# A change to a kernel

A Trainium2 kernel in raw Bass. Each change is traced through the code before it is run; then its result is given, and at the end why.

## The kernel

This version passes the check below. Parts that the changes do not touch are left out, as marked.

~~~python
import math
from contextlib import ExitStack
import concourse.bass as bass
from concourse import mybir
ALU = mybir.AluOpType
ACT = mybir.ActivationFunctionType
F32 = mybir.dt.float32
BF16 = mybir.dt.bfloat16
I32 = mybir.dt.int32
AX = mybir.AxisListType.X
P = 128
D = 128
BATCH, SEQ = 4, 1024
TOK = BATCH * SEQ
TILES = TOK // P
TPB = SEQ // P
# ... lines 17 to 19 left out
BANK = 512
class Kit:
    def __init__(self, nc, stack, shared=None):
        self.nc, self.stack = nc, stack
        self.shared = shared
    def sb(self, name, shape, dt=F32):
        return self.stack.enter_context(self.nc.sbuf_tensor(name, shape, dt))
    def ps(self, name, shape):
        return self.stack.enter_context(self.nc.psum_tensor(name, shape, F32))
    def sem(self, name):
        return self.nc.alloc_semaphore(name)
def counter(engine, sem, base=0):
    count = [0]
    def link(ins):
        count[0] += 1
        ins.then_inc(sem, 1)
        engine.wait_ge(sem, base + count[0])
    link.count = count
    return link
def over(ap, n):
    return ap.unsqueeze(len(ap.shape)).to_broadcast(list(ap.shape) + [n])
def over_mid(ap, n):
    return ap.unsqueeze(1).to_broadcast([ap.shape[0], n, ap.shape[1]])
def layer_norm(nc, tag, X, XN, XT, ident, gain=None, shift=None):
    GROUP = 8
    STEPS = TILES // GROUP
# ... lines 46 to 53 left out
        turned_ps = k.ps(f"{tag}_turned_ps", [P, 2, GROUP, P])
# ... lines 55 to 60 left out
        turned = k.sem(f"{tag}_turned")
        copied = k.sem(f"{tag}_copied")
        block = stack.enter_context(nc.Block())
# ... lines 64 to 101 left out
            def _(pe):
                for s in range(STEPS):
                    pe.wait_ge(normed, s + 1)
                    if s >= 2:
                        pe.wait_ge(copied, s - 1)
                    for t in range(GROUP):
                        last = pe.transpose(turned_ps[:, s % 2, t, :], XN[:, GROUP * s + t, :], ident)
                    last.then_inc(turned, 1)
# ... lines 110 to 118 left out
        kk = Kit(nc, stack)
# ... lines 120 to 128 left out
        v_ps = kk.ps(f"{tag}_v_ps", [P, 2, 4, D])
        projected = kk.sem(f"{tag}_projected")
# ... lines 131 to 137 left out
        v_out = kk.sem(f"{tag}_v_out")
        block = stack.enter_context(nc.Block())
        UNITS = 2 * CH
# ... lines 141 to 202 left out
        def _(sp):
            for u in range(UNITS):
                c, w = divmod(u, 2)
                sp.wait_ge(part3, u + 1)
                sp.dma_start(parts_dram[w].rearrange("s f t -> f s t")[:, :, c * CHUNK:(c + 1) * CHUNK],
                             parts[:, u % 2, :, :]).then_inc(stored[u % 2], 16)
            for b in range(2):
                sp.wait_ge(stored[b], 16 * CH)
# ... lines 211 to 224 left out
            def _(dve):
                link = counter(dve, step_done)
                link(dve.tensor_reduce(longest[:, :], longest2[:, :, :], AX, ALU.max))
                dve.tensor_tensor(square[:, :], longest[:, 0:1], longest[:, 1:2], ALU.mult).then_inc(square_done, 1)
                dve.wait_ge(row_done, 1)
                dve.tensor_reduce(top[:, :], row_ps[:, :], AX, ALU.max).then_inc(top_done, 1)
                dve.wait_ge(top_done, 1)
                dve.tensor_scalar(wide[:, :], top[:, :], SAFE_SCORE ** 2, None, ALU.is_gt)
            @block.tensor
            def _(pe):
                pe.wait_ge(square_done, 1)
                pe.matmul(row_ps[:, :], square[:, :], ident[0:HEADS, 0:HEADS], start=True, stop=True).then_inc(row_done, 1)
def attend(nc, tag, V, parts_dram, tables, op, out_all, ident):
    QT = TPB
    UNITS = QT * GH
# ... lines 240 to 247 left out
        table = tables["buffer"]
# ... lines 249 to 267 left out
        negated = k.sem(f"{tag}_negated")
        exped = k.sem(f"{tag}_exped")
        turned = k.sem(f"{tag}_turned")
# ... lines 271 to 277 left out
        block = stack.enter_context(nc.Block())
# ... lines 279 to 463 left out
    UNITS = JT * GH
    NG = (HEADS // GH) * BATCH
    SLOTS = 3
# ... lines 467 to 482 left out
        block = stack.enter_context(nc.Block())
# ... lines 484 to 621 left out
        inv = k.sb(f"{tag}_inv", [P, TILES, HEADS])
        t_ps = k.ps(f"{tag}_t_ps", [P, 4, NH, P])
        turned = k.sem(f"{tag}_turned")
        inverted = k.sem(f"{tag}_inverted")
        normed = k.sem(f"{tag}_normed")
        block = stack.enter_context(nc.Block())
        @block.tensor
        def _(pe):
            for t in range(TILES):
                b, qt = divmod(t, TPB)
                if t >= 4:
                    pe.wait_ge(normed, t - 3)
                for hg in range(NH):
                    last = pe.transpose(t_ps[:, t % 4, hg, :], out_t[:, hg * BATCH + b, qt * P:(qt + 1) * P], ident)
                last.then_inc(turned, 1)
        @block.vector
        def _(dve):
            for t in range(TILES):
                heads = t_ps[:, t % 4, :, :].rearrange("p g (h e) -> p (g h) e", e=VW)
                dve.wait_ge(turned, t + 1)
                dve.reciprocal(inv[:, t, :], heads[:, :, HD]).then_inc(inverted, 1)
                dve.wait_ge(inverted, t + 1)
                dve.tensor_tensor(out_all[:, t, :].rearrange("p (h e) -> p h e", e=HD), heads[:, :, 0:HD],
                                  over(inv[:, t, :], HD), ALU.mult).then_inc(normed, 1)
def project_out(nc, tag, out_all, w_out, b_out, X, ident):
    with ExitStack() as stack:
# ... lines 648 to 650 left out
        y_ps = k.ps(f"{tag}_y_ps", [P, 2, 4, D])
        turned = k.sem(f"{tag}_turned")
        copied = k.sem(f"{tag}_copied")
        projected = k.sem(f"{tag}_projected")
        biased = k.sem(f"{tag}_biased")
        added = k.sem(f"{tag}_added")
        block = stack.enter_context(nc.Block())
        STEPS = TILES // 4
        @block.tensor
        def _(pe):
            def turn(s):
                if s >= 2:
                    pe.wait_ge(copied, s - 1)
                for t in range(4):
                    last = pe.transpose(t_ps[:, s % 2, t, :], out_all[:, 4 * s + t, :], ident)
                last.then_inc(turned, 1)
            turn(0)
            for s in range(STEPS):
# ... lines 669 to 673 left out
                for t in range(4):
                    last = pe.matmul(y_ps[:, s % 2, t, :], out_t[:, s % 2, t, :], w_out, start=True, stop=True)
                last.then_inc(projected, 1)
        @block.scalar
        def _(act):
            for s in range(STEPS):
                act.wait_ge(turned, s + 1)
                if s >= 2:
                    act.wait_ge(projected, s - 1)
                act.copy(out_t[:, s % 2, :, :], t_ps[:, s % 2, :, :]).then_inc(copied, 1)
        @block.vector
        def _(dve):
            for s in range(STEPS):
                x = X[:, 4 * s:4 * s + 4, :]
                dve.tensor_tensor(x, x, over_mid(b_out, 4), ALU.add).then_inc(biased, 1)
                dve.wait_ge(projected, s + 1)
                dve.wait_ge(biased, s + 1)
                dve.tensor_tensor(x, x, y_ps[:, s % 2, :, :], ALU.add).then_inc(added, 1)
# ... lines 692 to 701 left out
        def _(pool):
            pool.iota(whole[:, :], pattern=[[1, WIN]], base=-(SEQ - P), channel_multiplier=-1).then_inc(counted, 1)
        @block.vector
        def _(dve):
            dve.wait_ge(counted, 1)
            dve.tensor_copy(distance[:, :], whole[:, :]).then_inc(made, 1)
        @block.scalar
        def _(act):
            act.wait_ge(made, 1)
            act.activation(distance[:, :], distance[:, :], ACT.Abs).then_inc(made, 1)
def attention_layer(nc, tag, X, w, ident, parts_dram, head_of, attend_all):
    with ExitStack() as stack:
        k = Kit(nc, stack)
        XN = k.sb(f"{tag}_XN", [P, TILES, D])
        V = k.sb(f"{tag}_V", [P, TILES, D])
        longest2 = k.sb(f"{tag}_longest2", [HEADS, 2, TOK // CHUNK])
        wide = k.sb(f"{tag}_wide", [1, 1], I32)
        with ExitStack() as inner:
            XT = Kit(nc, inner).sb(f"{tag}_XT", [P, TOK])
# ... lines 721 to 732 left out
def alibi_attention(nc, tag, X, w, ident, parts_dram, head_of):
    def attend_all(wide, V, out):
        with ExitStack() as stack:
# ... lines 736 to 743 left out
                def _(dve):
                    for h, s in enumerate(alibi_slopes()):
                        dve.memset(slopes[:, h:h + 1], -s)
# ... lines 747 to 751 left out
            def general():
                with ExitStack() as inner:
                    table = Kit(nc, inner).sb(f"{tag}_table", [P, GH, WIN])
# ... lines 755 to 758 left out
def decay_attention(nc, tag, X, w, ident, parts_dram, head_of):
    def attend_all(wide, V, out):
        with ExitStack() as stack:
            k2 = Kit(nc, stack)
            table = k2.sb(f"{tag}_table", [P, 1, WIN])
# ... lines 764 to 770 left out
                    def _(act):
                        act.activation(rate[:, :], w["decay"], ACT.Abs).then_inc(rate_set, 1)
                        act.wait_ge(rate_set, 1)
                        act.mul(rate[:, :], rate[:, :], -1.0).then_inc(rate_set, 1)
                        act.wait_ge(rate_set, 2)
                        act.activation(table[:, 0, :], table[:, 0, :], ACT.Exp, scale=rate[:, 0:1])
# ... lines 777 to 785 left out
def centred_attention(nc, tag, X, ident, parts_dram, shift_dram, head_of):
    with ExitStack() as stack:
        k = Kit(nc, stack)
        XN = k.sb(f"{tag}_XN", [P, TILES, D])
        with ExitStack() as inner:
            XT = Kit(nc, inner).sb(f"{tag}_XT", [P, TOK])
# ... lines 792 to 798 left out
            def _(dve):
                dve.tensor_tensor(X[:, :, :], X[:, :, :], XN[:, :, :], ALU.add)
# ... lines 801 to 823 left out
        block = stack.enter_context(nc.Block())
# ... lines 825 to 847 left out
        def _(pe):
            for n in range(TOK // BANK):
                pe.wait_ge(squared, n // (SEQ // BANK) + 1)
                pe.matmul(norm_ps[:, n * BANK:(n + 1) * BANK], head_of, squares[:, n * BANK:(n + 1) * BANK],
                          start=True, stop=True).then_inc(norm2_done, 1)
# ... lines 853 to 866 left out
        def _(sp):
            for b, c in enumerate(cut):
                sp.wait_ge(part3, b + 1)
                sp.dma_start(parts_dram[0].rearrange("s f t -> f s t")[:, :, c], parts[:, :, c]).then_inc(stored, 16)
            for b, c in enumerate(cut):
                sp.wait_ge(shift_done, b + 1)
                sp.dma_start(shift_dram[:, c], shift[:, c]).then_inc(stored, 16)
            sp.wait_ge(stored, 16 * 2 * BATCH)
# ... lines 875 to 879 left out
GATES = GROUPS + EXPERTS
# ... lines 881 to 883 left out
def route(nc, tag, Z, ZT, combine, w, ident):
    GROUP = 8
    STEPS = TILES // GROUP
    with ExitStack() as stack:
# ... lines 888 to 904 left out
        turned_ps = k.ps(f"{tag}_turned_ps", [P, 2, GROUP, P])
# ... lines 906 to 911 left out
        turned = k.sem(f"{tag}_turned")
        copied = k.sem(f"{tag}_copied")
# ... lines 914 to 916 left out
        block = stack.enter_context(nc.Block())
        cut = [slice(GROUP * s, GROUP * (s + 1)) for s in range(STEPS)]
        @block.scalar
        def _(act):
            for s, c in enumerate(cut):
                act.activation(scratch[:, c, :], Z[:, c, :], ACT.Square).then_inc(squared, 1)
            for s, c in enumerate(cut):
                act.wait_ge(ms_ready, s + 1)
                act.activation(std[:, c], ms[:, c], ACT.Sqrt, bias=eps[:, 0:1],
                               scale=1.0 / D).then_inc(std_ready, 1)
            for s in range(STEPS):
                act.wait_ge(turned, s + 1)
                act.activation(ZT[:, GROUP * P * s:GROUP * P * (s + 1)],
                               turned_ps[:, s % 2, :, :].rearrange("p t q -> p (t q)"), ACT.Copy,
                               scale=w["norm"]).then_inc(copied, 1)
# ... lines 932 to 934 left out
        def _(pe):
            for s in range(STEPS):
# ... lines 937 to 939 left out
                for t in range(GROUP):
                    last = pe.transpose(turned_ps[:, s % 2, t, :], scratch[:, GROUP * s + t, :], ident)
                last.then_inc(turned, 1)
            for s in range(STEPS):
                pe.wait_ge(copied, s + 1)
                for t in range(GROUP * s, GROUP * (s + 1)):
                    last = pe.matmul(gate_ps[:, t * GATES:(t + 1) * GATES], ZT[:, t * P:(t + 1) * P], w["gates"],
                                     start=True, stop=True)
            last.then_inc(gated, 1)
        @block.vector
        def _(dve):
            link = counter(dve, step_done)
            link(dve.memset(eps[:], RMS_EPS))
            for s, c in enumerate(cut):
                dve.wait_ge(squared, s + 1)
                dve.tensor_reduce(ms[:, c], scratch[:, c, :], AX, ALU.add).then_inc(ms_ready, 1)
            for s, c in enumerate(cut):
                dve.wait_ge(std_ready, s + 1)
                link(dve.reciprocal(rstd[:, c], std[:, c]))
                dve.tensor_tensor(scratch[:, c, :], Z[:, c, :], over(rstd[:, c], D), ALU.mult).then_inc(normed, 1)
# ... lines 960 to 967 left out
            dve.tensor_tensor(fine, fine, over(top[:, :, 1:], PER_GROUP), ALU.subtract).then_inc(shifted, 1)
# ... lines 969 to 994 left out
            link(dve.tensor_tensor(rank[:, :, :], rank[:, :, :], best[:, :, :], ALU.mult))
            link(dve.tensor_tensor(second[:, :, :], fine[:, :, :, 1], fine[:, :, :, 0], ALU.is_gt))
            out = combine[:, :, :].rearrange("p t (g e) -> p t g e", e=PER_GROUP)
            link(dve.tensor_tensor(out[:, :, :, 1], rank[:, :, :], second[:, :, :], ALU.mult))
            link(dve.tensor_tensor(out[:, :, :, 0], rank[:, :, :], out[:, :, :, 1], ALU.subtract))
def experts(nc, tag, Z, ZT, combine, w):
    CT = CHUNK // P
    UP_BANKS = 4
    with ExitStack() as stack:
        k = Kit(nc, stack)
        hidden = k.sb(f"{tag}_hidden", [P, FT, CHUNK])
        weighted = k.sb(f"{tag}_weighted", [P, EXPERTS, D])
        mixed = k.sb(f"{tag}_mixed", [P, D])
        up_ps = k.ps(f"{tag}_up_ps", [P, UP_BANKS, BANK])
        down_ps = k.ps(f"{tag}_down_ps", [P, 2, EXPERTS, D])
# ... lines 1010 to 1015 left out
        block = stack.enter_context(nc.Block())
        @block.tensor
        def _(pe):
            with pe.Fori(0, TOK // CHUNK) as c:
                for f in range(FT):
                    if f >= UP_BANKS:
                        pe.wait_ge(silu_done, c * FT + (f - UP_BANKS + 1))
                    pe.matmul(up_ps[:, f % UP_BANKS, :], w["w1"][:, f * P:(f + 1) * P],
                              ZT[:, bass.ds(c * CHUNK, CHUNK)], start=True, stop=True).then_inc(up_done, 1)
                pe.wait_ge(silu_done, c * FT + FT)
                for t in range(CT):
                    pe.wait_ge(down_out, c * CT + (t + 1))
                    for e in range(EXPERTS):
                        for h in range(HALVES):
                            last = pe.matmul(down_ps[:, t % 2, e, :],
# ... lines 1031 to 1033 left out
                    last.then_inc(down_done, 1)
        @block.scalar
        def _(act):
            with act.Fori(0, TOK // CHUNK) as c:
                for f in range(FT):
                    act.wait_ge(up_done, c * FT + (f + 1))
                    act.activation(hidden[:, f, :], up_ps[:, f % UP_BANKS, :], ACT.Silu).then_inc(silu_done, 1)
        @block.vector
        def _(dve):
            dve.sem_inc(down_out, 2)
            with dve.Fori(0, TOK // CHUNK) as c:
                for t in range(CT):
                    n = c * CT + t
                    dve.wait_ge(down_done, n + 1)
                    gate = combine[:, bass.ds(n, 1), :].rearrange("p o e -> p (o e)")
                    dve.tensor_tensor(weighted[:, :, :], down_ps[:, t % 2, :, :], over(gate, D),
                                      ALU.mult).then_inc(down_out, 1)
                    dve.wait_ge(down_out, n + 3)
                    dve.tensor_reduce(mixed[:, :], weighted[:, :, :].rearrange("p e d -> p d e"), AX,
                                      ALU.add).then_inc(summed, 1)
                    dve.wait_ge(summed, n + 1)
                    z = Z[:, bass.ds(n, 1), :].rearrange("p o d -> p (o d)")
                    dve.tensor_tensor(z, z, mixed[:, :], ALU.add).then_inc(z_added, 1)
                    dve.wait_ge(z_added, n + 1)
def moe_ffn(nc, tag, X, w, ident):
    with ExitStack() as stack:
        k = Kit(nc, stack)
        Z = k.sb(f"{tag}_Z", [P, TILES, D])
        ZT = k.sb(f"{tag}_ZT", [P, TOK])
        combine = k.sb(f"{tag}_combine", [P, TILES, EXPERTS])
        layer_norm(nc, f"{tag}_ln", X, Z, None, ident)
        for loop in range(LOOPS):
            route(nc, f"{tag}_route{loop}", Z, ZT, combine, w, ident)
            experts(nc, f"{tag}_experts{loop}", Z, ZT, combine, w)
        with nc.Block() as block:
            @block.vector
            def _(dve):
                dve.tensor_tensor(X[:, :, :], X[:, :, :], Z[:, :, :], ALU.add)
STEPS = BATCH
FH, FD = 16, 64
FW = FH * FD
def fast_weights(nc, tag, X, w, ident):
    with ExitStack() as stack:
        k = Kit(nc, stack)
# ... lines 1078 to 1257 stand in the diff
    with ExitStack() as stack:
        k = Kit(nc, stack)
        XN = k.sb(f"{tag}_XN", [P, TILES, D])
        XT = k.sb(f"{tag}_XT", [P, TOK])
        layer_norm(nc, f"{tag}_ln", X, XN, XT, ident)
        small = k.sb(f"{tag}_small", [P, TILES, LE + LR])
        top = k.sb(f"{tag}_top", [P, TILES])
        gates = k.sb(f"{tag}_gates", [P, TILES, LE], BF16)
        outer = k.sb(f"{tag}_outer", [P, TILES, LE * LR])
        outer_t = k.sb(f"{tag}_outer_t", [LE * LR, 2, 4, P])
        small_ps = k.ps(f"{tag}_small_ps", [P, TILES, LE + LR])
        t_ps = k.ps(f"{tag}_t_ps", [LE * LR, 2, 4, P])
        y_ps = k.ps(f"{tag}_y_ps", [P, 2, 4, D])
        small_done = k.sem(f"{tag}_small_done")
        step_done = k.sem(f"{tag}_step_done")
        shifted = k.sem(f"{tag}_shifted")
        exped = k.sem(f"{tag}_exped")
        outer_done = k.sem(f"{tag}_outer_done")
        turned = k.sem(f"{tag}_turned")
        copied = k.sem(f"{tag}_copied")
        projected = k.sem(f"{tag}_projected")
        added = k.sem(f"{tag}_added")
        block = stack.enter_context(nc.Block())
        LSTEPS = TILES // 4
        @block.tensor
        def _(pe):
            for t in range(TILES):
                last = pe.matmul(small_ps[:, t, :], XT[:, t * P:(t + 1) * P], w["lora"][:, D:D + LE + LR],
                                 start=True, stop=True)
            last.then_inc(small_done, 1)
            def turn(s):
                if s >= 2:
                    pe.wait_ge(copied, s - 1)
                for t in range(4):
                    last = pe.transpose(t_ps[:, s % 2, t, :], outer[:, 4 * s + t, :], ident)
                last.then_inc(turned, 1)
            pe.wait_ge(outer_done, 1)
            turn(0)
            for s in range(LSTEPS):
                if s + 1 < LSTEPS:
                    turn(s + 1)
                pe.wait_ge(copied, s + 1)
                if s >= 2:
                    pe.wait_ge(added, s - 1)
                for t in range(4):
                    tile = 4 * s + t
                    pe.matmul(y_ps[:, s % 2, t, :], XT[:, tile * P:(tile + 1) * P], w["lora"][:, 0:D],
                              start=True, stop=False)
                    last = pe.matmul(y_ps[:, s % 2, t, :], outer_t[:, s % 2, t, :], w["lora_b"],
                                     start=False, stop=True)
                last.then_inc(projected, 1)
        @block.scalar
        def _(act):
            act.wait_ge(shifted, 1)
            act.activation(small[:, :, 0:LE], small[:, :, 0:LE], ACT.Exp).then_inc(exped, 1)
            for s in range(LSTEPS):
                act.wait_ge(turned, s + 1)
                if s >= 2:
                    act.wait_ge(projected, s - 1)
                act.copy(outer_t[:, s % 2, :, :], t_ps[:, s % 2, :, :]).then_inc(copied, 1)
        @block.vector
        def _(dve):
            link = counter(dve, step_done)
            dve.wait_ge(small_done, 1)
            logits, mid = small[:, :, 0:LE], small[:, :, LE:]
            link(dve.tensor_tensor(logits, small_ps[:, :, 0:LE], over_mid(w["router_b"], TILES), ALU.add))
            link(dve.tensor_scalar(mid, small_ps[:, :, LE:], LORA_SCALE, None, ALU.mult))
            link(dve.tensor_reduce(top[:, :], logits, AX, ALU.max))
            dve.tensor_tensor(logits, logits, over(top[:, :], LE), ALU.subtract).then_inc(shifted, 1)
            dve.wait_ge(exped, 1)
            link(dve.tensor_reduce(top[:, :], logits, AX, ALU.add))
            link(dve.reciprocal(top[:, :], top[:, :]))
            link(dve.tensor_tensor(gates[:, :, :], logits, over(top[:, :], LE), ALU.mult))
            dve.tensor_tensor(outer[:, :, :].rearrange("p t (e r) -> p t e r", r=LR), over(gates[:, :, :], LR),
                              mid.unsqueeze(2).to_broadcast([P, TILES, LE, LR]), ALU.mult).then_inc(outer_done, 1)
            for s in range(LSTEPS):
                x = X[:, 4 * s:4 * s + 4, :]
                link(dve.tensor_tensor(x, x, over_mid(w["base_b"], 4), ALU.add))
                dve.wait_ge(projected, s + 1)
                dve.tensor_tensor(x, x, y_ps[:, s % 2, :, :], ALU.add).then_inc(added, 1)
WEIGHTS = {
    "a": {"qkv": [P, 3 * D], "out": [P, D], "b_qk": [P, 2], "b_v": [D], "b_out": [D]},
# ... lines 1340 to 1344 left out
def load(nc, tag, k, dram, names):
# ... lines 1346 to 1349 left out
    with nc.Block() as block:
        @block.sync
        def _(sp):
            for n, shape in names.items():
                src = dram[f"{tag[0]}_{n}"]
                if len(shape) == 1:
                    src = src.partition_broadcast(P)
                dst = tiles[n][:, :, :] if len(shape) == 3 else tiles[n][:, :]
                sp.dma_start(dst, src).then_inc(loaded, 16)
            sp.wait_ge(loaded, 16 * len(names))
    return {n: (t[:, :, :] if len(names[n]) == 3 else t[:, :]) for n, t in tiles.items()}
def build(nc, t, out, stages=8, first=0):
    with ExitStack() as stack:
        k = Kit(nc, stack)
        X = k.sb("X", [P, TILES, D])
        ident = k.sb("ident", [P, P])
        parts_dram = nc.dram_tensor("qk_parts", [2, 3, D, TOK], BF16, kind="Internal").ap()
# ... lines 1367 to 1372 left out
            def _(sp):
                sp.dma_start(X[:, :, :], x_dram).then_inc(read, 16)
                sp.wait_ge(read, 16)
            @block.gpsimd
            def _(pool):
                pool.memset(ident[:, :], 0.0).then_inc(ident_set, 1)
                pool.wait_ge(ident_set, 1)
                pool.affine_select(out=ident[:, :], in_=ident[:, :], compare_op=ALU.not_equal, fill=1.0,
                                   base=0, pattern=[[-1, P]], channel_multiplier=1).then_inc(ident_set, 1)
# ... lines 1382 to 1403 left out
                        def _(dve):
                            dve.memset(before[:, :, :], 0.0).then_inc(zeroed, 1)
                            dve.wait_ge(zeroed, 1)
                            for g in range(1, GROUPS):
                                dve.memset(before[:, g, 0:g], 1.0)
# ... lines 1409 to 1424 left out
            def _(sp):
                sp.dma_start(out.rearrange("b (t p) d -> p (b t) d", p=P), X[:, :, :]).then_inc(written, 16)
                sp.wait_ge(written, 16)
def layout(i):
# ... lines 1429 to 1445 left out
    heads = np.asarray(i["L1_attn_a_W_qkvb"]).reshape(FH, 3 * FD + 1, D)
# ... lines 1447 to 1455 left out
def kernel(**inputs):
# ... lines 1457 to 1461 left out
    dram = {n: nc.dram_tensor(f"in_{n}", a.shape, mybir.dt.from_np(a.dtype), kind="ExternalInput").ap()
# ... lines 1463 to 1467 left out
~~~

## The check

Each version is built for the chip and then run in the instruction-level simulator with its race detector on. The run must end, and the outputs must be finite and agree with the reference within bounds. A version can fail by a data race, a semaphore race, a deadlock, NaN or inf, wrong values, a read of memory that it has not written, or a refusal by the build. The simulator fills memory that was never written with NaN and refuses most reads of bytes that still belong to an earlier tile. The race detector takes semaphore waits and drains, with what follows from them, as order. Queue order serves between TensorE's matmuls and transposes, except in the row-tile case below; on another engine it does not order a compute instruction's write after an earlier compute instruction's read, whatever the distance. It also counts as data races, when nothing orders them, two engines on one PSUM bank and 32-partition quadrant, reads included; two matmuls from different row tiles of one tiling mode into one bank and quadrant; and two Pool instructions in which different Q7 cores both read or both write the same 16 partitions, the cores being counted from each operand's start partition. A wait on an engine's compute instruction covers its earlier compute instructions. Most reads of SBUF or PSUM bytes last written under another tensor's name are refused, padding included.

## Change 1, to the kernel above

~~~diff
--- before.py
+++ after.py
@@ -1078,180 +1078,330 @@
         H = k.sb(f"{tag}_H", [P, TILES, D])
         HT = k.sb(f"{tag}_HT", [P, TOK])
         layer_norm(nc, f"{tag}_ln", X, H, HT, ident)
-        with ExitStack() as inner:
-            recur(nc, f"{tag}_recur", Kit(nc, inner), H, HT, w, ident)
+        recur(nc, f"{tag}_recur", H, HT[:, :], w, ident)
         layer_norm(nc, f"{tag}_ln2", H, H, None, ident, gain=w["ln_g"], shift=w["ln_b"])
         with nc.Block() as block:
             @block.vector
             def _(dve):
                 dve.tensor_tensor(X[:, :, :], X[:, :, :], H[:, :, :], ALU.add)
-def recur(nc, tag, k, H, HT, w, ident):
-    BT = TPB
-    ht = k.sb(f"{tag}_ht", [P, STEPS, P])
-    q = k.sb(f"{tag}_q", [P, STEPS, FW])
-    key = k.sb(f"{tag}_k", [P, STEPS, FW])
-    v = k.sb(f"{tag}_v", [P, STEPS, FW])
-    low = k.sb(f"{tag}_low", [P, 2, FW])
-    prod = k.sb(f"{tag}_prod", [P, STEPS, FW])
-    mixed = k.sb(f"{tag}_mixed", [P, 2, FW])
-    mixed_t = k.sb(f"{tag}_mixed_t", [P, FW // P, P])
-    inv_q = k.sb(f"{tag}_inv_q", [P, STEPS, FH])
-    inv_k = k.sb(f"{tag}_inv_k", [P, STEPS, FH])
-    beta = k.sb(f"{tag}_beta", [P, STEPS, FH])
-    kk = k.sb(f"{tag}_kk", [P, STEPS, STEPS, FH])
-    kq = k.sb(f"{tag}_kq", [P, STEPS, STEPS, FH])
-    lower = k.sb(f"{tag}_lower", [P, STEPS, STEPS, FH])
-    coef = k.sb(f"{tag}_coef", [P, STEPS, STEPS, FH])
-    term = k.sb(f"{tag}_term", [P, STEPS, FH])
-    qkv_ps = k.ps(f"{tag}_qkv_ps", [P, 2, FW])
-    beta_ps = k.ps(f"{tag}_beta_ps", [P, BANK])
-    turned_ps = k.ps(f"{tag}_turned_ps", [P, FW // P, P])
-    y_ps = k.ps(f"{tag}_y_ps", [P, BANK])
-    ht_set = k.sem(f"{tag}_ht_set")
-    projected = k.sem(f"{tag}_projected")
-    beta_done = k.sem(f"{tag}_beta_done")
-    beta_exp = k.sem(f"{tag}_beta_exp")
-    low_done = k.sem(f"{tag}_low_done")
-    chain = k.sem(f"{tag}_chain")
-    qk_out = k.sem(f"{tag}_qk_out")
-    v_out = k.sem(f"{tag}_v_out")
-    act_step = k.sem(f"{tag}_act_step")
-    mixed_done = k.sem(f"{tag}_mixed_done")
-    turned = k.sem(f"{tag}_turned")
-    copied = k.sem(f"{tag}_copied")
-    attended = k.sem(f"{tag}_attended")
-    added = k.sem(f"{tag}_added")
-    block = k.stack.enter_context(nc.Block())
-    UNITS = 3 * STEPS
-    @block.gpsimd
-    def _(pool):
-        with pool.Fori(0, BT) as bt:
-            pool.wait_ge(projected, bt * UNITS)
-            pool.wait_ge(beta_done, bt)
-            for s in range(STEPS):
-                pool.tensor_copy(ht[:, s, :], HT[:, bass.ds(bt * P + s * SEQ, P)]).then_inc(ht_set, 1)
-    @block.tensor
-    def _(pe):
-        with pe.Fori(0, BT) as bt:
-            pe.wait_ge(ht_set, bt * STEPS + STEPS)
-            for u in range(UNITS):
-                kind, s = divmod(u, STEPS)
-                pe.wait_ge(qk_out, bt * (2 * STEPS) + min(2 * STEPS, max(u - 1, 0)))
-                if u > 2 * STEPS + 1:
-                    pe.wait_ge(v_out, bt * STEPS + (u - 1 - 2 * STEPS))
-                if u < 2:
-                    pe.wait_ge(v_out, bt * STEPS)
+def recur(nc, tag, H, HT, w, ident):
+    with ExitStack() as stack:
+        k = Kit(nc, stack)
+        kk = k.sb(f"{tag}_kk", [P, STEPS, STEPS, TPB, FH])
+        kq = k.sb(f"{tag}_kq", [P, STEPS, STEPS, TPB, FH])
+        sums = k.sb(f"{tag}_sums", [P, 2, STEPS, TPB, FH])
+        dots(nc, f"{tag}_dots", HT, w, kk, kq, sums)
+        combine_values(nc, f"{tag}_values", H, HT, w, kk, kq, sums, ident)
+def heads(ap):
+    return ap.rearrange("p s (h e) -> p s h e", e=FD)
+def one(ap):
+    return ap.rearrange("p s o h -> p s (o h)")
+def stage_tokens(act, HT, ht, b):
+    src = HT.rearrange("p (s t) -> p s t", s=STEPS)[:, :, bass.ds(b * P, P)]
+    return act.copy(ht, src)
+def dots(nc, tag, HT, w, kk, kq, sums):
+    PAIR = 2 * STEPS
+    SLOTS = 4
+    ORDER = (("kk", 1), ("kk", 2), ("kq", 0), ("kq", 1), ("kq", 2), ("kq", 3))
+    with ExitStack() as stack:
+        k = Kit(nc, stack)
+        ht = k.sb(f"{tag}_ht", [P, 2, STEPS, P])
+        vecs = k.sb(f"{tag}_vecs", [P, 2, PAIR, FW])
+        low = k.sb(f"{tag}_low", [P, 2, FW])
+        prod = k.sb(f"{tag}_prod", [P, 2, STEPS, FW])
+        prod3 = k.sb(f"{tag}_prod3", [P, STEPS - 1, FW])
+        vec_ps = k.ps(f"{tag}_vec_ps", [P, SLOTS, FW])
+        ht_set = k.sem(f"{tag}_ht_set")
+        projected = k.sem(f"{tag}_projected")
+        negated = k.sem(f"{tag}_negated")
+        low_done = k.sem(f"{tag}_low_done")
+        vec_out = k.sem(f"{tag}_vec_out")
+        prod_done = k.sem(f"{tag}_prod_done")
+        reduced = k.sem(f"{tag}_reduced")
+        prod3_done = k.sem(f"{tag}_prod3_done")
+        block = stack.enter_context(nc.Block())
+        @block.tensor
+        def _(pe):
+            with pe.Fori(0, TPB // 2) as i:
+                for half in range(2):
+                    b = i * 2 + half
+                    pe.wait_ge(ht_set, b + 1)
+                    for u in range(PAIR):
+                        pe.wait_ge(vec_out, b * PAIR + (u + 1))
+                        at = (FW if u < STEPS else 0) + 0
+                        for c in range(FW // BANK):
+                            last = pe.matmul(vec_ps[:, u % SLOTS, c * BANK:(c + 1) * BANK],
+                                             ht[:, half, u % STEPS, :],
+                                             w["qkv"][:, at + c * BANK:at + (c + 1) * BANK],
+                                             start=True, stop=True)
+                        last.then_inc(projected, 1)
+        @block.scalar
+        def _(act):
+            def tile(b, half, last):
+                if not last:
+                    stage_tokens(act, HT, ht[:, 1 - half, :, :], b + 1).then_inc(ht_set, 1)
+                for u in range(PAIR):
+                    n = b * PAIR + (u + 1)
+                    act.wait_ge(projected, n)
+                    act.wait_ge(vec_out, n + 2)
+                    act.activation(low[:, u % 2, :], vec_ps[:, u % SLOTS, :], ACT.Relu,
+                                   scale=-1.0).then_inc(negated, 1)
+                    act.wait_ge(negated, n)
+                    act.activation(low[:, u % 2, :], low[:, u % 2, :], ACT.Exp,
+                                   scale=-1.0).then_inc(low_done, 1)
+            stage_tokens(act, HT, ht[:, 0, :, :], 0).then_inc(ht_set, 1)
+            tile(0, 0, False)
+            with act.Fori(0, TPB // 2 - 1) as i:
+                tile(i * 2 + 1, 1, False)
+                tile(i * 2 + 2, 0, False)
+            tile(TPB - 1, 1, True)
+        @block.gpsimd
+        def _(pool):
+            with pool.Fori(0, TPB // 2) as i:
+                for half in range(2):
+                    b = i * 2 + half
+                    for m, (kind, t) in enumerate(ORDER):
+                        other = t if kind == "kk" else STEPS + t
+                        n = t if kind == "kk" else t + 1
+                        pool.wait_ge(vec_out, b * PAIR + (other + 1 + SLOTS))
+                        pool.wait_ge(reduced, b * len(ORDER) + (m + 1))
+                        pool.tensor_tensor(prod[:, m % 2, 0:n, :], vecs[:, half, 0:n, :],
+                                           vecs[:, half, other:other + 1, :].to_broadcast([P, n, FW]),
+                                           ALU.mult).then_inc(prod_done, 1)
+        @block.vector
+        def _(dve):
+            dve.sem_inc(vec_out, SLOTS)
+            dve.sem_inc(reduced, 2)
+            def take(b, half, u):
+                dve.wait_ge(low_done, b * PAIR + (u + 1))
+                dve.scalar_tensor_tensor(out=vecs[:, half, u, :], in0=vec_ps[:, u % SLOTS, :], scalar=0.0,
+                                         in1=low[:, u % 2, :], op0=ALU.max, op1=ALU.add).then_inc(vec_out, 1)
+            def reduce(b, m):
+                kind, t = ORDER[m]
+                n = t if kind == "kk" else t + 1
+                dve.wait_ge(prod_done, b * len(ORDER) + (m + 1))
+                dst = (kk if kind == "kk" else kq)[:, t, 0:n, bass.ds(b, 1), :]
+                dve.tensor_reduce(one(dst), heads(prod[:, m % 2, 0:n, :]), AX, ALU.add).then_inc(reduced, 1)
+            def last_keys(b, half):
+                n = STEPS - 1
+                dve.tensor_tensor(prod3[:, :, :], vecs[:, half, 0:n, :],
+                                  vecs[:, half, n:n + 1, :].to_broadcast([P, n, FW]), ALU.mult).then_inc(prod3_done, 1)
+                for which in range(2):
+                    dve.tensor_reduce(one(sums[:, which, :, bass.ds(b, 1), :]),
+                                      heads(vecs[:, half, which * STEPS:(which + 1) * STEPS, :]), AX, ALU.add)
+                dve.wait_ge(prod3_done, b + 1)
+                dve.tensor_reduce(one(kk[:, n, 0:n, bass.ds(b, 1), :]), heads(prod3[:, :, :]), AX, ALU.add)
+            def tile(b, half):
+                for u in range(PAIR):
+                    take(b, half, u)
+                    if u == 0:
+                        dve.wait_ge(vec_out, b * PAIR + SLOTS)
+                        last_keys(b - 1, 1 - half)
+                    elif u <= len(ORDER):
+                        reduce(b - 1, u - 1)
+            for u in range(PAIR):
+                take(0, 0, u)
+            with dve.Fori(0, TPB // 2 - 1) as i:
+                tile(i * 2 + 1, 1)
+                tile(i * 2 + 2, 0)
+            tile(TPB - 1, 1)
+            dve.wait_ge(vec_out, TPB * PAIR + SLOTS)
+            last_keys(TPB - 1, 1)
+            for m in range(len(ORDER)):
+                reduce(TPB - 1, m)
+def combine_values(nc, tag, H, HT, w, kk, kq, sums, ident):
+    with ExitStack() as stack:
+        k = Kit(nc, stack)
+        ht = k.sb(f"{tag}_ht", [P, 2, STEPS, P])
+        v = k.sb(f"{tag}_v", [P, 2, STEPS, FW])
+        prod1 = k.sb(f"{tag}_prod1", [P, 2, 2, FW])
+        prod2 = k.sb(f"{tag}_prod2", [P, 2, 3, FW])
+        prod3 = k.sb(f"{tag}_prod3", [P, 4, FW])
+        mixed = k.sb(f"{tag}_mixed", [P, 2, FW])
+        mixed_t = k.sb(f"{tag}_mixed_t", [P, 2, FW // P, P])
+        beta = k.sb(f"{tag}_beta", [P, STEPS, TPB, FH])
+        lower = mixed[:, :, :].rearrange("p a (t r b h) -> p (a t) r b h", t=2, r=STEPS, b=TPB)
+        coef = k.sb(f"{tag}_coef", [P, STEPS, STEPS, TPB, FH])
+        term = k.sb(f"{tag}_term", [P, STEPS, TPB, FH])
+        beta_ps = k.ps(f"{tag}_beta_ps", [P, TILES, FH])
+        v_ps = k.ps(f"{tag}_v_ps", [P, 2, FW])
+        turned_ps = k.ps(f"{tag}_turned_ps", [P, FW // P, P])
+        y_ps = k.ps(f"{tag}_y_ps", [P, 2, D])
+        beta_done = k.sem(f"{tag}_beta_done")
+        beta_exp = k.sem(f"{tag}_beta_exp")
+        chain = k.sem(f"{tag}_chain")
+        coef_done = k.sem(f"{tag}_coef_done")
+        ht_set = k.sem(f"{tag}_ht_set")
+        projected = k.sem(f"{tag}_projected")
+        v_out = k.sem(f"{tag}_v_out")
+        scaled = k.sem(f"{tag}_scaled")
+        scaled3 = k.sem(f"{tag}_scaled3")
+        summing = k.sem(f"{tag}_summing")
+        mixed_done = k.sem(f"{tag}_mixed_done")
+        turned = k.sem(f"{tag}_turned")
+        copied = k.sem(f"{tag}_copied")
+        attended = k.sem(f"{tag}_attended")
+        added = k.sem(f"{tag}_added")
+        block = stack.enter_context(nc.Block())
+        @block.tensor
+        def _(pe):
+            pe.sem_inc(turned, 2)
+            pe.sem_inc(attended, 2)
+            def project(b, half, s):
+                pe.wait_ge(v_out, b * STEPS + (s + 1))
                 for c in range(FW // BANK):
-                    at = kind * FW + c * BANK
-                    last = pe.matmul(qkv_ps[:, u % 2, c * BANK:(c + 1) * BANK], ht[:, s, :],
+                    at = 2 * FW + c * BANK
+                    last = pe.matmul(v_ps[:, s % 2, c * BANK:(c + 1) * BANK], ht[:, half, s, :],
                                      w["qkv"][:, at:at + BANK], start=True, stop=True)
                 last.then_inc(projected, 1)
-            for s in range(STEPS):
-                last = pe.matmul(beta_ps[:, s * FH:(s + 1) * FH], ht[:, s, :], w["qkv"][:, 3 * FW:3 * FW + FH],
+            def tile(b, half, final):
+                if not final:
+                    pe.wait_ge(ht_set, b + 2)
+                for t in range(STEPS):
+                    n = b * STEPS + (t + 1)
+                    pe.wait_ge(mixed_done, n + STEPS)
+                    pe.wait_ge(copied, n)
+                    for c in range(FW // P):
+                        last = pe.transpose(turned_ps[:, c, :], mixed[:, t % 2, c * P:(c + 1) * P], ident)
+                    last.then_inc(turned, 1)
+                    if not final:
+                        project(b + 1, 1 - half, t)
+                    pe.wait_ge(copied, n + 1)
+                    pe.wait_ge(added, n)
+                    for c in range(FW // P):
+                        last = pe.matmul(y_ps[:, t % 2, :], mixed_t[:, t % 2, c, :], w["out"][:, c, :],
+                                         start=(c == 0), stop=(c == FW // P - 1))
+                    last.then_inc(attended, 1)
+            for t in range(TILES):
+                last = pe.matmul(beta_ps[:, t, :], HT[:, t * P:(t + 1) * P], w["qkv"][:, 3 * FW:3 * FW + FH],
                                  start=True, stop=True)
             last.then_inc(beta_done, 1)
+            pe.wait_ge(ht_set, 1)
+            for s in range(STEPS):
+                project(0, 0, s)
+            with pe.Fori(0, TPB // 2 - 1) as i:
+                tile(i * 2, 0, False)
+                tile(i * 2 + 1, 1, False)
+            tile(TPB - 2, 0, False)
+            tile(TPB - 1, 1, True)
+        @block.scalar
+        def _(act):
+            act.sem_inc(v_out, 2)
+            act.sem_inc(copied, 1)
+            def take_value(b, half, s):
+                act.wait_ge(projected, b * STEPS + (s + 1))
+                act.copy(v[:, half, s, :], v_ps[:, s % 2, :]).then_inc(v_out, 1)
+            def tile(b, half, final):
+                if not final:
+                    stage_tokens(act, HT, ht[:, 1 - half, :, :], b + 1).then_inc(ht_set, 1)
+                for t in range(STEPS):
+                    n = b * STEPS + (t + 1)
+                    act.wait_ge(turned, n + 2)
+                    act.wait_ge(attended, n)
+                    act.copy(mixed_t[:, t % 2, :, :], turned_ps[:, :, :]).then_inc(copied, 1)
+                    if not final:
+                        if t == 0:
+                            act.wait_ge(mixed_done, b * STEPS + STEPS)
+                        take_value(b + 1, 1 - half, t)
+            act.wait_ge(beta_done, 1)
+            act.activation(beta[:, :, :, :].rearrange("p s b h -> p (s b) h"), beta_ps[:, :, :], ACT.Exp,
+                           scale=-1.0).then_inc(beta_exp, 1)
+            stage_tokens(act, HT, ht[:, 0, :, :], 0).then_inc(ht_set, 1)
+            for s in range(STEPS):
+                take_value(0, 0, s)
+            with act.Fori(0, TPB // 2 - 1) as i:
+                tile(i * 2, 0, False)
+                tile(i * 2 + 1, 1, False)
+            tile(TPB - 2, 0, False)
+            tile(TPB - 1, 1, True)
+        def of_tile(b, t, n):
+            return over(one(coef[:, t, 0:n, bass.ds(b, 1), :]), FD)
+        @block.gpsimd
+        def _(pool):
+            pool.wait_ge(coef_done, 1)
+            with pool.Fori(0, TPB // 2) as i:
+                for half in range(2):
+                    b = i * 2 + half
+                    for t, prod in ((1, prod1), (2, prod2)):
+                        pool.wait_ge(v_out, b * STEPS + (t + 3))
+                        pool.tensor_tensor(heads(prod[:, half, :, :]), heads(v[:, half, 0:t + 1, :]),
+                                           of_tile(b, t, t + 1), ALU.mult).then_inc(scaled, 1)
+        @block.vector
+        def _(dve):
+            dve.sem_inc(mixed_done, STEPS)
+            dve.sem_inc(added, 2)
+            link = counter(dve, chain)
+            link(dve.reciprocal(sums[:, :, :, :, :], sums[:, :, :, :, :]))
+            inv_k, inv_q = sums[:, 0, :, :, :], sums[:, 1, :, :, :]
+            link(dve.tensor_scalar(inv_q, inv_q, FD ** -0.5, None, ALU.mult))
             for t in range(STEPS):
-                pe.wait_ge(mixed_done, bt * STEPS + (t + 1))
-                pe.wait_ge(copied, bt * STEPS + t)
-                for c in range(FW // P):
-                    last = pe.transpose(turned_ps[:, c, :], mixed[:, t % 2, c * P:(c + 1) * P], ident)
-                last.then_inc(turned, 1)
-                pe.wait_ge(copied, bt * STEPS + (t + 1))
-                pe.wait_ge(added, bt * STEPS + t)
-                for c in range(FW // P):
-                    last = pe.matmul(y_ps[:, 0:D], mixed_t[:, c, :], w["out"][:, c, :], start=(c == 0),
-                                     stop=(c == FW // P - 1))
-                last.then_inc(attended, 1)
-    @block.scalar
-    def _(act):
-        with act.Fori(0, BT) as bt:
-            for u in range(UNITS):
-                kind, s = divmod(u, STEPS)
-                act.wait_ge(projected, bt * UNITS + (u + 1))
-                if kind == 2:
-                    act.copy(v[:, s, :], qkv_ps[:, u % 2, :]).then_inc(v_out, 1)
-                    continue
-                act.wait_ge(qk_out, bt * (2 * STEPS) + max(u - 1, 0))
-                act.activation(low[:, u % 2, :], qkv_ps[:, u % 2, :], ACT.Relu, scale=-1.0).then_inc(act_step, 1)
-                act.wait_ge(act_step, bt * (2 * STEPS) + (u + 1))
-                act.activation(low[:, u % 2, :], low[:, u % 2, :], ACT.Exp, scale=-1.0).then_inc(low_done, 1)
-            act.wait_ge(beta_done, bt + 1)
-            act.activation(beta[:, :, :], beta_ps[:, 0:STEPS * FH].rearrange("p (s h) -> p s h", h=FH), ACT.Exp,
-                           scale=-1.0).then_inc(beta_exp, 1)
+                for table, inv, n in ((kk, inv_k, t), (kq, inv_q, t + 1)):
+                    if n:
+                        row = table[:, t, 0:n, :, :]
+                        link(dve.tensor_tensor(row, row, inv_k[:, 0:n, :, :], ALU.mult))
+                        link(dve.tensor_tensor(row, row, inv[:, t:t + 1, :, :].to_broadcast([P, n, TPB, FH]), ALU.mult))
+            dve.wait_ge(beta_exp, 1)
+            link(dve.tensor_scalar(beta[:, :, :, :], beta[:, :, :, :], 1.0, None, ALU.add))
+            link(dve.reciprocal(beta[:, :, :, :], beta[:, :, :, :]))
+            def by(table, t, s):
+                return table[:, t, s:s + 1, :, :].to_broadcast([P, s + 1, TPB, FH])
             for t in range(STEPS):
-                act.wait_ge(turned, bt * STEPS + (t + 1))
-                act.wait_ge(attended, bt * STEPS + t)
-                act.copy(mixed_t[:, :, :], turned_ps[:, :, :]).then_inc(copied, 1)
-    def heads(ap):
-        return ap.rearrange("p s (h e) -> p s h e", e=FD)
-    @block.vector
-    def _(dve):
-        LINKS = 79
-        with dve.Fori(0, BT) as bt:
-            link = counter(dve, chain, bt * LINKS)
-            for u in range(2 * STEPS):
-                kind, s = divmod(u, STEPS)
-                dve.wait_ge(low_done, bt * (2 * STEPS) + (u + 1))
-                dve.scalar_tensor_tensor(out=(q, key)[kind][:, s, :], in0=qkv_ps[:, u % 2, :], scalar=0.0,
-                                         in1=low[:, u % 2, :], op0=ALU.max, op1=ALU.add).then_inc(qk_out, 1)
-            dve.wait_ge(qk_out, bt * (2 * STEPS) + 2 * STEPS)
-            for src, inv in ((q, inv_q), (key, inv_k)):
-                link(dve.tensor_reduce(inv[:, :, :], heads(src[:, :, :]), AX, ALU.add))
-                link(dve.reciprocal(inv[:, :, :], inv[:, :, :]))
-            link(dve.tensor_scalar(inv_q[:, :, :], inv_q[:, :, :], FD ** -0.5, None, ALU.mult))
-            dve.wait_ge(beta_exp, bt + 1)
-            link(dve.tensor_scalar(beta[:, :, :], beta[:, :, :], 1.0, None, ALU.add))
-            link(dve.reciprocal(beta[:, :, :], beta[:, :, :]))
-            for t in range(STEPS):
-                for dots, other, inv, n in ((kk, key, inv_k, t), (kq, q, inv_q, t + 1)):
-                    if n == 0:
-                        continue
-                    link(dve.tensor_tensor(prod[:, 0:n, :], key[:, 0:n, :],
-                                           other[:, t:t + 1, :].to_broadcast([P, n, FW]), ALU.mult))
-                    link(dve.tensor_reduce(dots[:, t, 0:n, :], heads(prod[:, 0:n, :]), AX, ALU.add))
-                    link(dve.tensor_tensor(dots[:, t, 0:n, :], dots[:, t, 0:n, :], inv_k[:, 0:n, :], ALU.mult))
-                    link(dve.tensor_tensor(dots[:, t, 0:n, :], dots[:, t, 0:n, :],
-                                           inv[:, t:t + 1, :].to_broadcast([P, n, FH]), ALU.mult))
-            for t in range(STEPS):
-                link(dve.tensor_copy(lower[:, t, t, :], beta[:, t, :]))
+                link(dve.tensor_copy(lower[:, t, t, :, :], beta[:, t, :, :]))
+                if t:
+                    link(dve.memset(lower[:, t, 0:t, :, :], 0.0))
                 for s in range(t):
-                    n = s + 1
-                    by = kk[:, t, s:s + 1, :].to_broadcast([P, n, FH])
-                    if s == 0:
-                        link(dve.memset(lower[:, t, 0:t, :], 0.0))
-                    link(dve.tensor_tensor(term[:, 0:n, :], lower[:, s, 0:n, :], by, ALU.mult))
-                    link(dve.tensor_tensor(lower[:, t, 0:n, :], lower[:, t, 0:n, :], term[:, 0:n, :],
-                                           ALU.subtract))
+                    link(dve.tensor_tensor(term[:, 0:s + 1, :, :], lower[:, s, 0:s + 1, :, :], by(kk, t, s), ALU.mult))
+                    link(dve.tensor_tensor(lower[:, t, 0:s + 1, :, :], lower[:, t, 0:s + 1, :, :],
+                                           term[:, 0:s + 1, :, :], ALU.subtract))
                 if t:
-                    link(dve.tensor_tensor(lower[:, t, 0:t, :], lower[:, t, 0:t, :],
-                                           beta[:, t:t + 1, :].to_broadcast([P, t, FH]), ALU.mult))
+                    link(dve.tensor_tensor(lower[:, t, 0:t, :, :], lower[:, t, 0:t, :, :],
+                                           beta[:, t:t + 1, :, :].to_broadcast([P, t, TPB, FH]), ALU.mult))
             for t in range(STEPS):
                 for s in range(t, -1, -1):
-                    n = s + 1
-                    by = kq[:, t, s:s + 1, :].to_broadcast([P, n, FH])
-                    if s == t:
-                        link(dve.tensor_tensor(coef[:, t, 0:n, :], lower[:, s, 0:n, :], by, ALU.mult))
-                    else:
-                        link(dve.tensor_tensor(term[:, 0:n, :], lower[:, s, 0:n, :], by, ALU.mult))
-                        link(dve.tensor_tensor(coef[:, t, 0:n, :], coef[:, t, 0:n, :], term[:, 0:n, :], ALU.add))
-                n = t + 1
-                if t == 0:
-                    dve.wait_ge(v_out, bt * STEPS + STEPS)
-                dve.wait_ge(turned, bt * STEPS + max(t - 1, 0))
-                by = over(coef[:, t, 0:n, :], FD)
-                dst = mixed[:, t % 2:t % 2 + 1, :] if t == 0 else prod[:, 0:n, :]
-                scaled = dve.tensor_tensor(heads(dst), heads(v[:, 0:n, :]), by, ALU.mult)
-                for r in range(1, n):
-                    link(scaled)
-                    a = prod[:, 0, :] if r == 1 else mixed[:, t % 2, :]
-                    scaled = dve.tensor_tensor(mixed[:, t % 2, :], a, prod[:, r, :], ALU.add)
-                scaled.then_inc(mixed_done, 1)
-                dve.wait_ge(mixed_done, bt * STEPS + (t + 1))
-            for t in range(STEPS):
-                dve.wait_ge(attended, bt * STEPS + (t + 1))
-                h = H[:, bass.ds(bt + t * BT, 1), :].rearrange("p o d -> p (o d)")
-                dve.tensor_tensor(h, h, y_ps[:, 0:D], ALU.add).then_inc(added, 1)
-            assert link.count[0] == LINKS, link.count[0]
+                    dst = coef[:, t, 0:s + 1, :, :] if s == t else term[:, 0:s + 1, :, :]
+                    link(dve.tensor_tensor(dst, lower[:, s, 0:s + 1, :, :], by(kq, t, s), ALU.mult))
+                    if s < t:
+                        link(dve.tensor_tensor(coef[:, t, 0:s + 1, :, :], coef[:, t, 0:s + 1, :, :],
+                                               term[:, 0:s + 1, :, :], ALU.add))
+            dve.sem_inc(coef_done, 1)
+            def add_output(b, t):
+                dve.wait_ge(attended, b * STEPS + (t + 3))
+                h = H[:, bass.ds(t * TPB + b, 1), :].rearrange("p o d -> p (o d)")
+                dve.tensor_tensor(h, h, y_ps[:, t % 2, :], ALU.add).then_inc(added, 1)
+            def tile(b, half, first):
+                def room(t):
+                    dve.wait_ge(turned, b * STEPS + (t + 1))
+                dve.wait_ge(v_out, b * STEPS + 3)
+                room(0)
+                dve.tensor_tensor(heads(mixed[:, 0:1, :]), heads(v[:, half, 0:1, :]), of_tile(b, 0, 1),
+                                  ALU.mult).then_inc(mixed_done, 1)
+                if not first:
+                    add_output(b - 1, STEPS - 1)
+                dve.wait_ge(v_out, b * STEPS + (STEPS + 2))
+                dve.tensor_tensor(heads(prod3[:, :, :]), heads(v[:, half, :, :]), of_tile(b, 3, 4),
+                                  ALU.mult).then_inc(scaled3, 1)
+                dve.wait_ge(scaled, b * 2 + 1)
+                room(1)
+                dve.tensor_tensor(mixed[:, 1, :], prod1[:, half, 0, :], prod1[:, half, 1, :], ALU.add).then_inc(mixed_done, 1)
+                add_output(b, 0)
+                dve.wait_ge(scaled3, b + 1)
+                dve.tensor_tensor(prod3[:, 0:2, :], prod3[:, 0:2, :], prod3[:, 2:4, :], ALU.add).then_inc(summing, 1)
+                dve.wait_ge(scaled, b * 2 + 2)
+                dve.tensor_tensor(prod2[:, half, 0, :], prod2[:, half, 0, :], prod2[:, half, 1, :], ALU.add).then_inc(summing, 1)
+                dve.wait_ge(summing, b * 2 + 2)
+                room(2)
+                dve.tensor_tensor(mixed[:, 0, :], prod2[:, half, 0, :], prod2[:, half, 2, :], ALU.add).then_inc(mixed_done, 1)
+                add_output(b, 1)
+                room(3)
+                dve.tensor_tensor(mixed[:, 1, :], prod3[:, 0, :], prod3[:, 1, :], ALU.add).then_inc(mixed_done, 1)
+                add_output(b, 2)
+            dve.wait_ge(coef_done, 1)
+            tile(0, 0, True)
+            with dve.Fori(0, TPB // 2 - 1) as i:
+                tile(i * 2 + 1, 1, False)
+                tile(i * 2 + 2, 0, False)
+            tile(TPB - 1, 1, False)
+            add_output(TPB - 1, STEPS - 1)
 LE, LR = 8, 8
 LORA_SCALE = 16 / LR
 def lora_ffn(nc, tag, X, w, ident):
~~~

### Trace

1. The diff, in order.
- `fast_weights`: calls `recur` with `HT[:, :]` and no inner Kit.
- `recur`: allocates `kk`, `kq`, `sums`, then runs two phases. The helpers `heads`, `one` and `stage_tokens` are new.
- `dots`: `ht`, `vecs`, `low`, `prod`, `prod3`, `vec_ps` (4 slots). Semaphores `ht_set`, `projected`, `negated`, `low_done`, `vec_out`, `prod_done`, `reduced`, `prod3_done`. The products move to Pool.
- `combine_values`: double-buffered `ht`, `v`, `prod1`, `prod2`, `mixed`, `mixed_t`. `lower` becomes a view of `mixed`, and PSUM holds `beta_ps`, `v_ps`, `turned_ps`, `y_ps [P, 2, D]`. Semaphore bases are raised by `sem_inc`.
- The old single-loop `recur` goes, with its waits, including `pe.wait_ge(added, bt * STEPS + t)`, which kept one output in flight.

2. Space. In `dots`: 4096 + 65536 + 8192 + 32768 + 12288 = 122880 bytes. In `combine_values`: 4096 + 32768 + 16384 + 24576 + 16384 + 8192 + 8192 + 2048 + 8192 + 2048 = 122880 bytes, the same. Around them, in the printed code: X, H, HT 49152; ident 512; kk, kq, sums 20480; together 70144. The weight shapes are left out. If qkv is 3088 columns (12352), out is 4096 and the norm rows are 1024, these come to 210496 against about 212,800. It fits on that reading; the unseen weights leave it short of certain. PSUM in `dots`: 4 x 4096 = 16 KiB, all eight banks. In the second phase the data come to 2048 + 8192 + 4096 + 1024 = 15 KiB, in 1 + 4 + 2 + 1 = 8 banks, which fits.

3. `vec_ps` slots. `vec_out` starts at 4. PE at unit j = b*8+u waits for j+1, so j-3 takes are done and unit j-4 has left the slot. For j=0 and j=3 this is met at once; j=4 needs one take. ACT's read precedes that take through `low_done`. Each slot covers two whole banks, so neighbouring slots do not collide.

4. `low` and `ht`. ACT waits `vec_out` n+2, so n-2 takes are real and `low[u % 2]` is free. Exp waits `negated` n. Staging `ht[:, 1 - half]` comes after ACT waited for all of tile b-1's `projected`, so PE has read it.

5. Pool products. With `other + 1 + SLOTS`, the operand `other` has been taken; for kq 3, other=7 and the wait is b*8+12, eight takes. `reduced` starts at 2, so item m-2 has been reduced before `prod[:, m % 2]` is rewritten. Pool has SBUF operands only.

6. Could DVE overwrite `vecs` or `prod3` after its own reads with nothing between? `take(b + 1, ...)` waits for `low_done` (b+1)*8+1. ACT raised that only after `vec_out` showed take (b,6), which follows `last_keys(b-1)` on DVE; a wait on it covers the reads. Pool's reads ended before tile b's six `reduce` waits passed. For `prod3`, `dve.wait_ge(vec_out, b * PAIR + SLOTS)` requires tile b-1's last take, which follows the earlier `last_keys`. The suspicion ends there.

7. `lower` as a view: t=2, r=4, b=8, h=16 gives 1024 elements per `a`, and (a t) has uniform step 512. Every use is linked, and the first write of `mixed` stands after the last link. `coef_done` is raised after that link too, so Pool reads finished coefficients.

8. `v` and `prod1/2`. ACT writes `v[:, 1 - half]` after `mixed_done` b*4+4, which with base 4 means tile b-1 is fully mixed, its `scaled` waits included. Pool's write of `prod1[half]` follows `v_out`, itself behind tile b-2's mixing. DVE's rewrite of `prod3` follows `v_out` b*4+6; ACT's take (b,3) came after `turned` covered item (b-1,3), whose mixing read `prod3`. All ordered.

9. `mixed`, `mixed_t`, `turned_ps`. `room` leaves `turned` at items up to j-2. `copied` starts at 1, so PE waits for item j-1's copy before rewriting `turned_ps`. ACT's `attended` n gives j-1 attended items, freeing its `mixed_t` slot.

10. `y_ps`. `[P, 2, D]` in fp32 is 1024 bytes: slot 0 is bytes 0-511 and slot 1 is bytes 512-1023, both in one 2 KiB bank. The question is whether the depth-two scheme keeps PE and DVE apart on that bank. PE runs `pe.wait_ge(added, n)` with n = j+1 and `added` starting at 2, so only j-1 adds are required: items up to j-2. For j=0 and j=1 nothing is needed.

11. First trips: PE writes item 0 into slot 0 and `attended` becomes 3. DVE's `add_output(0, 0)` waits `attended` 3 and reads slot 0. PE's item 1 waits `added` 2, met by the seed, and writes slot 1. Can another wait order them? PE's item 1 needs `mixed_done` 6, that is, the second mixed; DVE issues that before `add_output(0, 0)`, so it does not cover the add. PE also needs `copied` 3; ACT's copy of item 1 needs `turned` 4 and `attended` 2, neither from the add. ACT's waits for `take_value` concern `projected` and, at t=0, `mixed_done` 4 from the seed. The opposite direction has none either: the add waits only for item 0's matmuls.

12. Middle trip, b=3, t=2, j=14: PE waits `added` 15, thirteen adds, items 0-12. The add of item 13 reads slot 1 while PE writes slot 0. `mixed_done` for item 14 is issued before `add_output(b, 1)`, the add of item 13. Last trip, j=31: items up to 29 only, with the same gap. The Trainium skill's PSUM page says that disjoint columns of one bank and quadrant still collide between TensorE writes and VectorE reads, and that guarding must be by bank and quadrant. All 128 partitions are used, so every quadrant overlaps. The `start=True` clearing the other slot's bits is harmless, since its sum is complete.

13. Remaining: does `v_ps` have this flaw? Its slots are two banks each. `beta_ps` fills its own bank and is read once after `beta_done`. No wait cycle appears: DVE adds item j-1 only after issuing mixed j, and PE's demand on adds lags by two.

14. Weighing: the `y_ps` pair is unordered on every schedule, from the first tile on. The space total is the only earlier risk, and it adds up inside the limit on the plausible weight shapes. The forecast is a data race: a PSUM bank conflict between PE's matmul for output j and DVE's add of output j-1.

Verdict before the run: it fails with a data race (chance of passing: 5 in 100).

### Result

The version failed with a data race.

~~~text
PsumBankConflict: PSUM bank conflict (core 0): PE WRITE(f_recur_values_y_ps) and the earlier DVE READ(f_recur_values_y_ps) both use PSUM bank 7, partitions 0-31, and nothing orders them: the earlier instruction is DVE instruction #2251 and engine PE is only synchronized with DVE instructions through #2250.
Prior Instruction I-17351 : DVE TensorTensor wait:S[f_recur_values_attended]>=3 out=[dt.float32@f_H_set:[[4096, 128], [1, 128]]] in=[dt.float32@f_H_set:[[4096, 128], [1, 128]], dt.float32@f_recur_values_y_ps_set:[[256, 128], [1, 128]]] op=AluOpType.add  update:S[f_recur_values_added]++1
Current Instruction I-16653 :  PE Matmult wait:S[f_recur_values_added]>=R[PE_tmp_16620] out=[dt.float32@f_recur_values_y_ps_set+128:[[256, 128], [1, 128]]] in=[dt.float32@f_out_set:[[1024, 128], [1, 128]], dt.float32@f_recur_values_mixed_t_set+1024:[[2048, 128], [1, 128]]] start_tensor_calc=True stop_tensor_calc=False tile_size=(128, 128) tile_position=(0, 0) 
~~~

## Trying a fix

Steps 10 to 12 found it: `y_ps [P, 2, D]` puts both slots in bank 7. DVE #2251 is `add_output(0, 0)`, waiting for `attended` 3; PE's write at offset +128 is item 1, whose `added` 2 is met by the seed, leaving PE ordered only through #2250.

~~~diff
--- before.py
+++ after.py
@@ -1224,8 +1224,8 @@
         coef = k.sb(f"{tag}_coef", [P, STEPS, STEPS, TPB, FH])
         term = k.sb(f"{tag}_term", [P, STEPS, TPB, FH])
-        beta_ps = k.ps(f"{tag}_beta_ps", [P, TILES, FH])
         v_ps = k.ps(f"{tag}_v_ps", [P, 2, FW])
         turned_ps = k.ps(f"{tag}_turned_ps", [P, FW // P, P])
-        y_ps = k.ps(f"{tag}_y_ps", [P, 2, D])
+        y_ps = k.ps(f"{tag}_y_ps", [P, 2, BANK])
+        beta_ps = y_ps[:, 0, :].rearrange("p (t h) -> p t h", h=FH)
         beta_done = k.sem(f"{tag}_beta_done")
         beta_exp = k.sem(f"{tag}_beta_exp")
@@ -1270,5 +1270,5 @@
                     pe.wait_ge(added, n)
                     for c in range(FW // P):
-                        last = pe.matmul(y_ps[:, t % 2, :], mixed_t[:, t % 2, c, :], w["out"][:, c, :],
+                        last = pe.matmul(y_ps[:, t % 2, 0:D], mixed_t[:, t % 2, c, :], w["out"][:, c, :],
                                          start=(c == 0), stop=(c == FW // P - 1))
                     last.then_inc(attended, 1)
@@ -1368,5 +1368,5 @@
                 dve.wait_ge(attended, b * STEPS + (t + 3))
                 h = H[:, bass.ds(t * TPB + b, 1), :].rearrange("p o d -> p (o d)")
-                dve.tensor_tensor(h, h, y_ps[:, t % 2, :], ALU.add).then_inc(added, 1)
+                dve.tensor_tensor(h, h, y_ps[:, t % 2, 0:D], ALU.add).then_inc(added, 1)
             def tile(b, half, first):
                 def room(t):
~~~

Each output slot now has its own bank, and `added` still frees a slot after item j-2. PSUM totals 8192 + 4096 + 4096 = 16384 bytes, exactly full, because `beta_ps` becomes a view of slot 0. ACT's beta read precedes PE's first output through `beta_exp`, DVE's chain and `mixed_done`. The view keeps one tensor name. The risks are the exact fit and a fault after the first report; neither shows in the printed waits. Chance of passing: 90 in 100.

The patched version passed the check.

The pass bears out the cause: with each slot in its own bank, the conflict is gone and the build takes PSUM at exactly 16 KiB. It was not run on a chip. The patch cures the fault and adds no wait, so two outputs may still be in flight. It gives up only the separate bank of `beta_ps`. The printed code shows no other place to mend.

## Why change 1 failed

The deciding rule is the message's own and that of the Trainium skill's PSUM page: two engines may not be unordered on one bank and quadrant, even at disjoint columns. Counting slots does not satisfy it when both slots lie in one bank.

The removed kernel also kept `y_ps` in one bank, but its `pe.wait_ge(added, bt * STEPS + t)` demanded every earlier add before the next output.

By that page the fault is real on a chip too if the accesses overlap: the run completes with status 1004, and the colliding reads mostly return wrong data.

The trace in hindsight. The forecast was right, and steps 10 to 12 decided it. Two statements in step 1 are inexact, and neither bears on the verdict. `heads` is not new: the removed `recur` defined the same function inside itself, and the change moves it to module level. The products do not all move to Pool: DVE still computes `prod3` in `last_keys`, and in `combine_values` it computes the products for t = 0 and t = 3. Step 2's SBUF total (210496 of about 212,800) rested on guessed weight shapes; the result settles only that the build found room. The closures of steps 3 to 9 are supported by the patched version, which passed with those waits unchanged. Step 13 holds for `v_ps` and for the absence of a wait cycle; its `beta_ps`, alone in a bank there, shares slot 0 of `y_ps` in the patched version and is still read before PE's first output.

To carry over. When the waits on a PSUM buffer let one engine work in one slot while another engine works in the next, check in bytes that the two slots share no 2 KiB bank on the same 32-partition quadrant. Where they do share one, each access of one engine must be ordered against each access of the other, whatever the columns.
